# A change to a kernel

A Trainium2 kernel in raw Bass. Each change is traced through the code before it is run; then its result is given, and at the end why.

## The inputs

From the reference program:

~~~python
kernel_name = 'mk_cond_resid_d4_seqx_r8_704b70'
~~~

The reference program's inputs, by name, type and shape:

~~~text
x: float32 [8, 128, 512]
itok_B_0_7: int32 [8]
itok_B_0_2: int32 [8]
itok_Bx16_0_63: int32 [8, 16]
itok_B_207_1644: int32 [8]
itok_B_0_23: int32 [8]
L0_cond_W: float32 [512, 512]
L0_cond_Wr: float32 [8, 512]
L0_cond_A: float32 [8, 16, 512]
L0_cond_B: float32 [8, 512, 16]
L1_cond_W: float32 [512, 512]
L1_cond_lora_A: float32 [5, 512, 32]
L1_cond_lora_B_w: float32 [512, 32]
L2_cond_Wq: float32 [4096, 512]
L2_cond_Wk: float32 [1024, 512]
L2_cond_Wv: float32 [1024, 512]
L2_cond_Wo: float32 [512, 4096]
L2_cond_q_norm_w: float32 [128]
L2_cond_k_norm_w: float32 [128]
L2_cond_k_cache: float32 [64, 32, 8, 128]
L2_cond_v_cache: float32 [64, 32, 8, 128]
L3_cond_W: float32 [512, 512]
L3_cond_b: float32 [512]
L3_cond_lora_As: float32 [32, 512, 16]
L3_cond_lora_Bs: float32 [32, 16, 512]
~~~

## The kernel

This version passes the check below. Parts that the changes do not touch are left out, as marked.

~~~python
from contextlib import ExitStack
import numpy as np
import concourse.bass as bass
from concourse import mybir
FP32 = mybir.dt.float32
FP32R = mybir.dt.float32r
BF16 = mybir.dt.bfloat16
I32 = mybir.dt.int32
U32 = mybir.dt.uint32
ALU = mybir.AluOpType
ACT = mybir.ActivationFunctionType
B, T, DM = 8, 128, 512
P = 128
KC = DM // P
E, R0 = 8, 16
R1, R3 = 32, 16
HQ, HK, D = 32, 8, 128
REP = HQ // HK
PAGES, PSIZE, NPP = 64, 32, 16
L = NPP * PSIZE
NK = L + T
KT = NK // P
KCT = L // P
N_IT = HK * B
EPS = 1e-6
LANG_BIAS, SCALING0, SCALING1, SCALING3 = 5.0, 2.0, 0.5, 2.0
MASKED = -1e30
# ... lines 28 to 36 stand in the diff
C3 = float(np.float32(TWO_PI - C1 - C2))
ROUND = float(1.5 * 2**23)
PI_BELOW = float(np.float32(3.1415925))
def ge(eng, sem, value):
    if isinstance(value, int) and value <= 0:
        return
    eng.wait_ge(sem, value)
def wait_apart(eng, sem, value, passed):
    eng.wait_ge(sem, value)
    if not isinstance(value, int):
        eng.sem_inc(passed, 1)
def matmul3(pe, out, lhs, rhs, start, stop):
    pe.matmul(out, lhs[0], rhs[0], start=start, stop=False)
    pe.matmul(out, lhs[0], rhs[1], start=False, stop=False)
    return pe.matmul(out, lhs[1], rhs[0], start=False, stop=stop)
def f32(ap):
    return ap.bitcast(FP32)
def build(nc, x, xT, W, a1, b1, a3, b3, bcat0, bias3, kv_cache, table, q_w, k_w, inv_freq, ids, out):
    ctx = ExitStack()
    with ctx:
        def sb(name, shape, dt=FP32):
            return ctx.enter_context(nc.sbuf_tensor(name, shape, dt))
        def sem(name):
            return ctx.enter_context(nc.semaphore(name))
        resid = sb("resid", [P, B, DM])
        xTr = sb("xTr", [P, B, KC, T])
        WH = sb("WH", [P, 2 * WG], FP32R)
        WL = sb("WL", [P, 2 * WG], FP32R)
        Wraw = sb("Wraw", [P, WPIECE])
        ident = sb("ident", [P, P])
        tabs = sb("tabs", [P, B, 4, D])
        mask_all = sb("mask_all", [P, B, L], BF16)
        mask = sb("mask", [P, NK], BF16)
        adapters = sb("adapters", [P, B * KC * R1])
        adapter_rows = sb("adapter_rows", [P, 2 * B + 1], U32)
        select = sb("select", [P, 2, B])
        chosen = sb("chosen", [P, 2])
        key_rows = sb("key_rows", [P, N_IT * KCT], U32)
        rows = sb("rows", [P, KCT], U32)
        biasb = sb("biasb", [P, DM])
        neg_half = sb("neg_half", [P, 8])
        XH = sb("XH", [P, KC, T], FP32R)
        XL = sb("XL", [P, KC, T], FP32R)
        KV = sb("KV", [P, KT, 2 * D])
        VH = sb("VH", [P, KT, D], FP32R)
        VL = sb("VL", [P, KT, D], FP32R)
        KTH = sb("KTH", [P, NK], FP32R)
        KTL = sb("KTL", [P, NK], FP32R)
        QTH = sb("QTH", [P, REP * T], FP32R)
        QTL = sb("QTL", [P, REP * T], FP32R)
        rt1 = sb("rt1", [P, (REP + 1) * D])
        rt2 = sb("rt2", [P, (REP + 1) * D])
        roped = sb("roped", [P, (REP + 1) * D])
        knew = sb("knew", [P, D])
        S = sb("S", [P, REP, NK])
        PH = sb("PH", [P, 3, REP * T], FP32R)
        PL = sb("PL", [P, 3, REP * T], FP32R)
        OH = sb("OH", [P, REP * T], FP32R)
        OL = sb("OL", [P, REP * T], FP32R)
# ... lines 96 to 103 left out
        SP = [ctx.enter_context(nc.psum_tensor(f"SP{i}", [P, 1024], FP32)) for i in range(2)]
        PP = [ctx.enter_context(nc.psum_tensor(f"PP{i}", [P, 512], FP32)) for i in range(2)]
        MA = ctx.enter_context(nc.psum_tensor("MA", [P, 512], FP32))
        MB = ctx.enter_context(nc.psum_tensor("MB", [P, 512], FP32))
        def wcol(piece):
            return ((piece + NPIECE) % (2 * NPIECE)) * WPIECE
        passed = sem("passed")
        def piece_col(i):
            return ((i + 2 * NPIECE) % (2 * NPIECE)) * WPIECE
        def split(eng, hi, lo, src, hi_done, count):
            eng.tensor_scalar(hi, src, 1.0, 1.0, ALU.mult, ALU.mult).then_inc(hi_done, 1)
            wait_apart(eng, hi_done, count, passed)
            return eng.tensor_tensor(lo, src, f32(hi), ALU.subtract)
# ... lines 117 to 393 stand in the diff
        nc.gpsimd.indirect_dma_start(v["adapters"][:, b * n:(b + 1) * n], None, a_rows, bass.IndirectOffsetOnAxis(
            ap=v["adapter_rows"][:, layer * B + b:layer * B + b + 1], axis=0)).then_inc(loaded, 16)
    if layer:
        nc.gpsimd.indirect_dma_start(v["adapters"][:, B * n:B * n + DM], None, v["b3"], bass.IndirectOffsetOnAxis(
            ap=v["adapter_rows"][:, 2 * B:2 * B + 1], axis=0)).then_inc(loaded, 16)
def over_batches(eng, body):
    half = B // 2
    body(0, 0, 0)
    body(1, 1, half)
    with eng.Fori(1, half - 1) as m:
        body(2 * m, 0, m)
        body(2 * m + 1, 1, m + half)
    body(B - 2, 0, half - 1)
# ... lines 407 to 412 stand in the diff
    SP, PP, MT = v["SP"], v["PP"], (v["MA"], v["MB"])
    kv = v["KV"][:, :, :].rearrange("p a b -> p (a b)")
    S = v["S"]
    select = v["select"][:, layer, :]
    groups = B * rank // P
    n = KC * rank
# ... lines 419 to 421 left out
    Braw = v["adapters"][:, B * n:B * n + DM] if layer else kv[:, 0:DM]
    flat = lambda t: v[t][:, :, :].rearrange("p a b -> p (a b)")[:, 0:KC * P]
    hi_lo = [(v["QTH"][:, :], v["QTL"][:, :]), (flat("VH"), flat("VL"))][0:groups]
    A = [[t.rearrange("p (c r) -> p c r", c=KC) for t in pair] for pair in hi_lo]
    A4 = [[t.rearrange("p (c b r) -> p c b r", c=KC, b=per) for t in pair] for pair in hi_lo]
    BH, BL = v["PH"][:, 0, :], v["PL"][:, 0, :]
    X = [[t[:, :, :].rearrange("p c t -> p (c t)") for t in (XH, XL)], [v[t][:, 0:DM] for t in ("KTH", "KTL")]]
    xs = [S[:, u, 0:DM] for u in range(2)]
    y = [S[:, 2 + u, 0:DM] for u in range(2)]
# ... lines 431 to 439 stand in the diff
    def row(b):
        return resid[:, bass.ds(b, 1), :].rearrange("p a d -> p (a d)")
# ... lines 442 to 468 stand in the diff
                if exists(k - 2):
                    ge(act, xT_done, k - 1)
                    ge(act, y_done, k - 1)
                act.activation(xs[u], row(b), ACT.Copy).then_inc(x_copied, 1)
            def high_xT(k, u):
                act.wait_ge(xT_done, k + 1)
                ge(act, base_done, k - 1)
                act.activation(X[u][0], MT[u][:, :], ACT.Copy).then_inc(xT_high, 1)
            def high_low(k, u):
# ... lines 478 to 480 left out
                act.activation(low[u][0], PP[u][:, 0:T], ACT.Copy, scale=chosen[:, u:u + 1]).then_inc(low_high, 1)
            def keep_yT(k, u, b):
                act.wait_ge(yT_done, k + 1)
                act.activation(xTr[:, bass.ds(b, 1), :, :].rearrange("p a c t -> p (a c t)"), SP[u][:, DM:2 * DM],
                               ACT.Copy).then_inc(yT_kept, 1)
            def step(k, u, b):
                high_low(k, u)
# ... lines 488 to 496 stand in the diff
            for g in range(groups):
                act.activation(A4[g][0], Araw[g], ACT.Copy).then_inc(ab_high, 1)
            high_xT(0, 0)
            if not last_layer:
                act.wait_ge(b_loaded, 16 * per)
            act.activation(BH, Braw, ACT.Copy).then_inc(ab_high, 1)
# ... lines 503 to 506 left out
        def _(dve):
            def choose(k, u, b):
                dve.tensor_copy(chosen[:, u:u + 1], select[:, bass.ds(b, 1)]).then_inc(chosen_done, 1)
# ... lines 510 to 516 left out
            def add(k, u):
                dve.wait_ge(base_done, k + 1)
                if last_layer:
                    dve.wait_ge(x_biased, k + 1)
                    ge(dve, stored[u], 16 * (k // 2))
                else:
                    ge(dve, y_kept, k - 1)
                    ge(dve, yT_done, k - 1)
                    dve.wait_ge(x_copied, k + 1)
                dve.tensor_tensor(y[u], SP[u][:, 0:DM], xo[u] if last_layer else xs[u], ALU.add).then_inc(y_done, 1)
# ... lines 527 to 533 stand in the diff
            for g in range(groups):
                dve.wait_ge(ab_high, g + 1)
                dve.tensor_tensor(A4[g][1], Araw[g], f32(A4[g][0]), ALU.subtract).then_inc(ab_split, 1)
            low_xT(0, 0)
            dve.wait_ge(ab_high, groups + 1)
            dve.tensor_tensor(BL, Braw, f32(BH), ALU.subtract).then_inc(ab_split, 1)
            over_batches(dve, step)
        @block.tensor
        def _(pe):
# ... lines 543 to 554 left out
            def x_of(u, c):
                return X[u][0][:, c * T:(c + 1) * T], X[u][1][:, c * T:(c + 1) * T]
# ... lines 557 to 564 left out
            def times_w(k, u, chunks):
                if chunks[0] == 0:
                    ge(pe, y_done, k - 1)
                for c in chunks:
                    at = wbase + c * DM
                    matmul3(pe, SP[u][:, 0:DM], x_of(u, c), (WH[:, at:at + DM], WL[:, at:at + DM]), c == 0, False)
            def times_b(k, u):
                pe.wait_ge(low_split, k + 1)
                if isinstance(k, int) and k == 0:
                    pe.wait_ge(ab_split, groups + 1)
                matmul3(pe, SP[u][:, 0:DM], low[u], (BH, BL), False, True).then_inc(base_done, 1)
            def step(k, u, b):
                times_a(k, u)
                times_w(k, u, range(KC // 2))
                if exists(k + 1):
                    transpose_x(k + 1, 1 - u)
                times_w(k, u, range(KC // 2, KC))
                if not last_layer and exists(k - 1):
                    transpose_y(k - 1, 1 - u)
                times_b(k, u)
# ... lines 585 to 588 left out
def attention(nc, sem, v):
    (resid, xTr, XH, XL, WH, WL, Wraw, ident, tabs, mask_all, mask, KV, key_rows, rows, VH, VL, KTH, KTL, QTH, QTL, rt1, rt2,
     roped, knew, S, PH, PL, OH, OL, squares, ssq, var, rstd, mx, nbias, rsum, rinv, SP, PP, MA, MB,
     neg_half) = (v[k] for k in (
         "resid xTr XH XL WH WL Wraw ident tabs mask_all mask KV key_rows rows VH VL KTH KTL QTH QTL rt1 rt2 "
         "roped knew S PH PL OH OL squares ssq var rstd mx nbias rsum rinv SP PP MA MB neg_half").split())
    kv_cache, W = v["kv_cache"], v["W"]
# ... lines 596 to 610 left out
    with nc.Block() as block:
        @block.sync
        def _(sp):
            def load_piece(i):
                p = i + NPIECE
                sp.dma_start(Wraw[:, :], W[bass.ds(p // NPIECE, 1), :, bass.ds((p % NPIECE) * WPIECE, WPIECE)]
                             .rearrange("g p n -> p (g n)")).then_inc(w_loaded, 16)
# ... lines 618 to 748 left out
        def _(dve):
# ... lines 750 to 753 left out
            def rope_mults(j, at, n, src, table, read):
                wide = [P, n, D]
                x3 = src.rearrange("p (h d) -> p h d", h=n)
                for k, t in enumerate((rt1, rt2)):
                    last = dve.tensor_tensor(t[:, at:at + n * D].rearrange("p (h d) -> p h d", h=n), x3,
# ... lines 759 to 982 left out
def kernel(**inputs):
    import concourse.bacc as bacc
    from concourse.bass_utils import run_bass_kernel_spmd
    a = {k: np.asarray(x) for k, x in inputs.items()}
    def chunks(w):
# ... lines 988 to 994 stand in the diff
    W[HK + 1, :, W_BASE3:] = chunks(a["L3_cond_W"]).reshape(P, -1)
    for g in range(HK):
        rows = slice(g * REP * D, (g + 1) * REP * D)
        kv = np.concatenate([a["L2_cond_Wk"][g * D:(g + 1) * D], a["L2_cond_Wv"][g * D:(g + 1) * D]], 0)
        W[g + 1, :, W_Q:W_KV] = chunks(a["L2_cond_Wq"][rows]).reshape(P, -1)
# ... lines 1000 to 1029 left out
~~~

## The check

Each version is built for the chip and then run in the instruction-level simulator with its race detector on. The run must end, and the outputs must be finite and agree with the reference within bounds. A version can fail by a data race, a semaphore race, a deadlock, NaN or inf, wrong values, a read of memory that it has not written, or a refusal by the build. The simulator fills memory that was never written with NaN and refuses most reads of bytes that still belong to an earlier tile. The race detector takes semaphore waits and drains, with what follows from them, as order. Queue order serves between TensorE's matmuls and transposes, except in the row-tile case below; on another engine it does not order a compute instruction's write after an earlier compute instruction's read, whatever the distance. It also counts as data races, when nothing orders them, two engines on one PSUM bank and 32-partition quadrant, reads included; two matmuls from different row tiles of one tiling mode into one bank and quadrant; and two Pool instructions in which different Q7 cores both read or both write the same 16 partitions, the cores being counted from each operand's start partition. A wait on an engine's compute instruction covers its earlier compute instructions. Most reads of SBUF or PSUM bytes last written under another tensor's name are refused, padding included.

## Change 1, to the kernel above

~~~diff
--- before.py
+++ after.py
@@ -28,9 +28,9 @@
 WG = 5120
 NPIECE = 8
 WPIECE = WG // NPIECE
+AR = E * R0 + E
 W_Q, W_KV, W_O = 0, KC * REP * D, KC * (REP * D + 2 * D)
-W_BASE0, W_AR, W_BASE1, W_BASE3 = 0, KC * DM, W_O, W_O
-AR = E * R0 + E
+W_AR, W_BASE0, W_BASE1, W_BASE3 = 0, KC * AR, W_O, W_O
 TWO_PI = 2 * np.pi
 C1 = 6.28125
 C2 = float(np.float32(int((TWO_PI - C1) * 2.0**21) / 2.0**21))
@@ -117,277 +117,312 @@
         def low_part(lo, hi, src):
             return nc.gpsimd.tensor_tensor(lo, src, f32(hi), ALU.subtract)
         adapters1_in, adapters3_in = sem("adapters1_in"), sem("adapters3_in")
-        setup(nc, sem, locals())
         layer0(nc, sem, locals())
         lora_layer(nc, sem, locals(), "l1", 0, R1, W_BASE1 + WG, adapters1_in, 16 * B, None)
         attention(nc, sem, locals())
         lora_layer(nc, sem, locals(), "l3", 1, R3, W_BASE3, adapters3_in, 16 * (B + 1), out)
-def setup(nc, sem, v):
-    ident, tabs, mask_all, mask, neg_half, WH, WL, Wraw = (
-        v[k] for k in ("ident", "tabs", "mask_all", "mask", "neg_half", "WH", "WL", "Wraw"))
-    ang, turns, red = (v["S"][:, i, 0:B * D // 2].rearrange("p (b f) -> p b f", b=B) for i in range(3))
-    cosv = v["S"][:, 3, 0:B * D // 2].rearrange("p (b f) -> p b f", b=B)
-    sinv = v["rt2"][:, 0:B * D // 2].rearrange("p (b f) -> p b f", b=B)
-    redc = v["roped"][:, 0:B * D // 2].rearrange("p (b f) -> p b f", b=B)
-    keyno = v["rt1"][:, 0:L]
-    invf = v["knew"][:, 0:D // 2]
-    qw, kw = v["rt1"][:, 512:640], v["KV"][:, 0, 0:D]
-    seqi = v["KV"][:, 1, 0:B].bitcast(I32)
-    seqf, pos, tokno, key_in_page = (v["KV"][:, 2, 16 * i:16 * i + B] for i in range(4))
-    adapter_i = v["KV"][:, 1, 32:32 + 2 * B].bitcast(I32)
-    adapter_f, picked = v["KV"][:, 1, 64:64 + 2 * B], v["KV"][:, 1, 96:96 + B]
-    slot, batch_in_4 = (v["KV"][:, 1, 112 + 16 * i:112 + 16 * i + n] for i, n in ((0, 2), (1, B)))
-    b_row, batch_no = v["KV"][:, 1, 144:145], v["KV"][:, 1, 160:160 + B]
-    pages_i = v["KV"][:, 3, 0:B * KCT].bitcast(I32)
-    pages, first_rows = (v["KV"][:, 4, 32 * i:32 * i + B * KCT] for i in range(2))
-    loaded, w_loaded, const, w_high, w_low, step, sin_done, cos_done, tok_in, pages_in, rows_found = (
-        sem(f"setup_{n}") for n in ("loaded", "w_loaded", "const", "w_high", "w_low", "step", "sin", "cos", "tok", "pages", "rows"))
-    ids = v["ids"]
-    n_ids = 2 * B
+def layer0(nc, sem, v):
+    ident, tabs, mask_all, mask, neg_half, WH, WL, Wraw, resid, xTr, XH, XL, KV, S, select = (v[k] for k in (
+        "ident tabs mask_all mask neg_half WH WL Wraw resid xTr XH XL KV S select").split())
+    SP, PP, MT, rt1, rt2, roped, knew = v["SP"], v["PP"], (v["MA"], v["MB"]), v["rt1"], v["rt2"], v["roped"], v["knew"]
+    NH = E * R0
+    flat_tabs = tabs[:, :, :, :].rearrange("p b n d -> p (b n d)")
+    third = (KC * AR + KC * DM) // 2
+    ends = [0, third, 2 * third, 3 * third, 3 * third + WPIECE, WG]
+    part_raw = [flat_tabs[:, 0:third], flat_tabs[:, third:2 * third], flat_tabs[:, 2 * third:3 * third], Wraw[:, :],
+                v["adapters"][:, 0:ends[5] - ends[4]]]
+    w = WG
+    part_hi_lo = [(WH[:, w + ends[i]:w + ends[i + 1]], WL[:, w + ends[i]:w + ends[i + 1]]) for i in range(5)]
+    def pairs(t):
+        return t.rearrange("p (b f) -> p b f", b=B)
+    N2 = B * D // 2
+    ang, turns, red, cosv = (pairs(S[:, i, 0:N2]) for i in range(4))
+    Braw = S[:, :, N2:N2 + P]
+    sinv, redc = pairs(rt2[:, 0:N2]), pairs(roped[:, 0:N2])
+    keyno = rt1[:, 0:L]
+    invf = knew[:, 0:D // 2]
+    qw, kw = rt1[:, 512:640], KV[:, 0, 0:D]
+    ids_i, ids_f = KV[:, 1, 0:4 * B].bitcast(I32), KV[:, 1, 32:32 + 4 * B]
+    adapter_f, seqf, lang = ids_f[:, 0:2 * B], ids_f[:, 2 * B:3 * B], ids_f[:, 3 * B:4 * B]
+    picked, slot, b_row, batch_in_side, batch_no = (
+        KV[:, 1, 64 + 16 * i:64 + 16 * i + n] for i, n in enumerate((B, 2, 1, B, B)))
+    pos, tokno, key_in_page = (KV[:, 2, 16 * i:16 * i + B] for i in range(3))
+    pages_i = KV[:, 3, 0:B * KCT].bitcast(I32)
+    pages, first_rows = (KV[:, 4, 32 * i:32 * i + B * KCT] for i in range(2))
+    enum, lang_bias = rt2[:, 512:512 + B * E], roped[:, 512:512 + B * E]
+    all8 = lambda t: t.rearrange("p (b e) -> p b e", b=B)
+    small = [[KV[:, 0, 128 + 64 * u + 8 * i:136 + 64 * u + 8 * i] for i in range(8)] for u in range(2)]
+    diff, ediff, esum, w0, w1 = ([KV[:, 2, 128 + 8 * u + i:129 + 8 * u + i] for u in range(2)] for i in range(5))
+    hg = [KV[:, 3 + u, 128:128 + NH] for u in range(2)]
+    X = [[t[:, :, :].rearrange("p c t -> p (c t)") for t in (XH, XL)], [v[t][:, 0:DM] for t in ("KTH", "KTL")]]
+    H = [(v["OH"][:, u * NH:(u + 1) * NH], v["OL"][:, u * NH:(u + 1) * NH]) for u in range(2)]
+    BH, BL = v["PH"][:, 0, :], v["PL"][:, 0, :]
+    names = ("const ids_in invf_in norms_in x0T_in xT_in x_in pages_in b_in zeros part_high part_split b_high b_split "
+             "trig angles sines misc rows_found x_high x_split routed base logits top place diff exp index w0 w1 g gated hT "
+             "hT_high hT_split lora added").split()
+    (const, ids_in, invf_in, norms_in, x0T_in, xT_in, x_in, pages_in, b_in, zeros, part_high, part_split, b_high,
+     b_split, trig, angles, sines, misc, rows_found, x_high, x_split, routed, base_done, logits_done, top_done, place_done,
+     diff_done, exp_done, index_done, w0_done, w1_done, g_done, gated, hT_done, hT_high, hT_split, lora_done, added) = (
+         sem(f"l0_{n}") for n in names)
+    part_in = [sem(f"l0_part{i}_in") for i in range(5)]
+    N_CONST = 5 + P // PSIZE
+    exists = step_exists
+    def batch(t, b):
+        return t[:, bass.ds(b, 1), :].rearrange("p a d -> p (a d)")
+    def batch_xT(b):
+        return xTr[:, bass.ds(b, 1), :, :].rearrange("p a c t -> p (a c t)")
     with nc.Block() as block:
         @block.sync
         def _(sp):
+            sp.dma_start(ids_i, v["ids"].partition_broadcast(P)).then_inc(ids_in, 16)
+            for i in range(5):
+                sp.dma_start(part_raw[i], v["W"][0, :, ends[i]:ends[i + 1]]).then_inc(part_in[i], 16)
+                if i == 1:
+                    sp.dma_start(Braw, v["bcat0"].rearrange("k (a n) -> k a n", a=REP)).then_inc(b_in, 16)
             for q in range(P // PSIZE):
                 sp.dma_start(pages_i[q * PSIZE:(q + 1) * PSIZE, :], v["table"][q, :].partition_broadcast(PSIZE))\
                     .then_inc(pages_in, 16)
-            for i in range(NPIECE):
-                if i:
-                    sp.wait_ge(w_low, i)
-                sp.dma_start(Wraw[:, :], v["W"][0, :, i * WPIECE:(i + 1) * WPIECE]).then_inc(w_loaded, 16)
-            sp.wait_ge(w_loaded, 16 * NPIECE)
-            sp.wait_ge(pages_in, 16 * P // PSIZE)
         @block.scalar
         def _(act):
-            for dst, src in (
-                (seqi, ids[n_ids:n_ids + B].partition_broadcast(P)),
-                (invf, v["inv_freq"].partition_broadcast(P)),
-                (qw, v["q_w"].partition_broadcast(P)),
-                (kw, v["k_w"].partition_broadcast(P)),
-                (v["xTr"][:, :, :, :], v["xT"]),
-                (v["resid"][:, :, :], v["x"].rearrange("b t d -> t b d")),
-                (v["biasb"][:, :], v["bias3"].partition_broadcast(P)),
-                (adapter_i, ids[0:n_ids].partition_broadcast(P)),
-            ):
-                act.dma_start(dst, src).then_inc(loaded, 16)
-            act.wait_ge(step, 8)
-            act.activation(sinv, red, ACT.Sin).then_inc(sin_done, 1)
-            act.wait_ge(step, 12)
-            act.activation(cosv, redc, ACT.Sin).then_inc(cos_done, 1)
-            act.wait_ge(loaded, 16 * 8)
+            def high_x(k, u, b):
+                ge(act, base_done, k - 1)
+                act.activation(X[u][0], batch_xT(b), ACT.Copy).then_inc(x_high, 1)
+            def high_part(i):
+                act.wait_ge(part_in[i], 16)
+                act.activation(part_hi_lo[i][0], part_raw[i], ACT.Copy).then_inc(part_high, 1)
+            def high_h(k, u):
+                act.wait_ge(hT_done, k + 1)
+                ge(act, lora_done, k - 1)
+                act.activation(H[u][0], MT[u][:, 0:NH], ACT.Copy).then_inc(hT_high, 1)
+            def step(k, u, b):
+                if past_first(k) and exists(k + 1):
+                    high_x(k + 1, 1 - u, batch_after(u, b))
+                act.wait_ge(diff_done, k + 1)
+                act.activation(ediff[u], diff[u], ACT.Exp).then_inc(exp_done, 1)
+                if exists(k - 1):
+                    high_h(k - 1, 1 - u)
+            act.dma_start(invf, v["inv_freq"].partition_broadcast(P)).then_inc(invf_in, 16)
+            act.dma_start(xTr[:, 0, :, :], v["xT"][:, 0, :, :]).then_inc(x0T_in, 16)
+            act.dma_start(xTr[:, 1:B, :, :], v["xT"][:, 1:B, :, :]).then_inc(xT_in, 16)
+            act.wait_ge(x0T_in, 16)
+            high_x(0, 0, 0)
+            high_part(0)
+            high_part(1)
+            act.dma_start(resid[:, :, :], v["x"].rearrange("b t d -> t b d")).then_inc(x_in, 16)
+            for dst, src in ((qw, v["q_w"]), (kw, v["k_w"]), (v["biasb"][:, :], v["bias3"])):
+                act.dma_start(dst, src.partition_broadcast(P)).then_inc(norms_in, 16)
+            act.wait_ge(xT_in, 16)
+            high_x(1, 1, B // 2)
+            act.wait_ge(b_in, 16)
+            act.activation(BH.rearrange("p (a n) -> p a n", a=REP), Braw, ACT.Copy).then_inc(b_high, 1)
+            for i in range(2, 5):
+                high_part(i)
+            act.wait_ge(angles, 1)
+            act.activation(sinv, red, ACT.Sin).then_inc(sines, 1)
+            act.activation(cosv, redc, ACT.Sin).then_inc(sines, 1)
+            over_batches(act, step)
+            high_h(B - 1, 1)
+            act.wait_ge(norms_in, 48)
         @block.gpsimd
         def _(pool):
-            pool.iota(keyno, pattern=[[1, L]], base=0, channel_multiplier=0,
-                      allow_small_or_imprecise_dtypes=True).then_inc(const, 1)
-            pool.iota(tokno[:, 0:1], pattern=[[0, 1]], base=0, channel_multiplier=1,
-                      allow_small_or_imprecise_dtypes=True).then_inc(const, 1)
-            pool.iota(batch_no, pattern=[[1, B]], base=0, channel_multiplier=0,
-                      allow_small_or_imprecise_dtypes=True).then_inc(const, 1)
-            pool.iota(batch_in_4, pattern=[[0, B * R1 // P], [1, P // R1]], base=0, channel_multiplier=0,
-                      allow_small_or_imprecise_dtypes=True).then_inc(const, 1)
+            def iota(out, pattern, per_partition):
+                pool.iota(out, pattern=pattern, base=0, channel_multiplier=per_partition,
+                          allow_small_or_imprecise_dtypes=True).then_inc(const, 1)
+            iota(tokno[:, 0:1], [[0, 1]], 1)
+            iota(enum, [[0, B], [1, E]], 0)
+            iota(batch_no, [[1, B]], 0)
+            iota(batch_in_side, [[0, B * R1 // P], [1, P // R1]], 0)
+            iota(keyno, [[1, L]], 0)
             for q in range(P // PSIZE):
-                pool.wait_ge(const, 4 + q)
-                pool.iota(key_in_page[q * PSIZE:(q + 1) * PSIZE, 0:1], pattern=[[0, 1]], base=0, channel_multiplier=1,
-                          allow_small_or_imprecise_dtypes=True).then_inc(const, 1)
-            pool.wait_ge(const, 4 + P // PSIZE)
-            pool.memset(ident[:, :], 0.0).then_inc(tok_in, 1)
-            wait_apart(pool, tok_in, 1, v["passed"])
+                pool.wait_ge(const, 5 + q)
+                iota(key_in_page[q * PSIZE:(q + 1) * PSIZE, 0:1], [[0, 1]], 1)
+            pool.wait_ge(const, N_CONST)
+            pool.memset(ident[:, :], 0.0).then_inc(zeros, 1)
+            pool.wait_ge(zeros, 1)
             pool.affine_select(out=ident[:, :], in_=ident[:, :], compare_op=ALU.not_equal, fill=1.0, base=0,
-                               pattern=[[-1, P]], channel_multiplier=1)
+                               pattern=[[-1, P]], channel_multiplier=1).then_inc(zeros, 1)
             pool.memset(neg_half[:, :], -0.5)
             pool.memset(mask[:, :], 0.0)
-            for i in range(NPIECE):
-                wait_apart(pool, w_loaded, 16 * (i + 1), v["passed"])
-                c = v["wcol"](i)
-                v["split"](pool, WH[:, c:c + WPIECE], WL[:, c:c + WPIECE], Wraw[:, :], w_high, i + 1).then_inc(w_low, 1)
+            for i in range(2, 5):
+                wait_apart(pool, part_high, i + 1, v["passed"])
+                v["low_part"](part_hi_lo[i][1], part_hi_lo[i][0], part_raw[i]).then_inc(part_split, 1)
             pool.wait_ge(rows_found, 1)
+            pool.wait_ge(part_split, 5)
             load_adapters(nc, v, 0, v["a1"], R1, v["adapters1_in"])
+            pool.wait_ge(norms_in, 48)
+            pool.wait_ge(sines, 2)
+            full = [P, B, 2, D // 2]
+            for n, (t, norm) in enumerate(((cosv, qw), (sinv, qw), (cosv, kw), (sinv, kw))):
+                pool.tensor_tensor(tabs[:, :, n, :].rearrange("p b (a f) -> p b a f", a=2),
+                                   t.unsqueeze(2).broadcast_to(full),
+                                   norm.rearrange("p (a f) -> p a f", a=2).unsqueeze(1).broadcast_to(full), ALU.mult)
         @block.vector
         def _(dve):
-            count = [0]
-            def done(ins):
-                count[0] += 1
-                ins.then_inc(step, 1)
-                dve.wait_ge(step, count[0])
-            half = [P, B, D // 2]
-            dve.wait_ge(loaded, 16 * 8)
-            dve.wait_ge(const, 4 + P // PSIZE)
-            done(dve.tensor_copy(seqf, seqi))
-            done(dve.tensor_scalar(pos, seqf, tokno[:, 0:1], None, ALU.add))
-            done(dve.tensor_tensor(ang, pos.unsqueeze(2).broadcast_to(half), invf.unsqueeze(1).broadcast_to(half),
-                                   ALU.mult))
-            done(dve.tensor_scalar(turns, ang, float(1 / TWO_PI), ROUND, ALU.mult, ALU.add))
-            done(dve.tensor_scalar(turns, turns, ROUND, None, ALU.subtract))
-            done(dve.scalar_tensor_tensor(out=red, in0=turns, scalar=-C1, in1=ang, op0=ALU.mult, op1=ALU.add))
-            done(dve.scalar_tensor_tensor(out=ang, in0=turns, scalar=-C2, in1=red, op0=ALU.mult, op1=ALU.add))
-            done(dve.scalar_tensor_tensor(out=red, in0=turns, scalar=-C3, in1=ang, op0=ALU.mult, op1=ALU.add))
-            done(dve.tensor_scalar(redc, red, float(np.pi / 2), None, ALU.add))
-            done(dve.tensor_scalar(turns, redc, PI_BELOW, -TWO_PI, ALU.is_gt, ALU.mult))
-            done(dve.tensor_tensor(redc, redc, turns, ALU.add))
-            done(dve.tensor_scalar(redc, redc, PI_BELOW, -PI_BELOW, ALU.min, ALU.max))
-            dve.wait_ge(sin_done, 1)
-            dve.wait_ge(cos_done, 1)
-            full = [P, B, 2, D // 2]
-            for n, (trig, w) in enumerate(((cosv, qw), (sinv, qw), (cosv, kw), (sinv, kw))):
-                dve.tensor_tensor(tabs[:, :, n, :].rearrange("p b (a f) -> p b a f", a=2),
-                                  trig.unsqueeze(2).broadcast_to(full),
-                                  w.rearrange("p (a f) -> p a f", a=2).unsqueeze(1).broadcast_to(full), ALU.mult)
-            dve.wait_ge(pages_in, 16 * P // PSIZE)
-            done(dve.tensor_copy(pages, pages_i))
-            done(dve.tensor_scalar(first_rows, pages, float(PSIZE), key_in_page[:, 0:1], ALU.mult, ALU.add))
-            for g in range(HK):
-                dve.tensor_scalar(v["key_rows"][:, g * B * KCT:(g + 1) * B * KCT], first_rows,
-                                  float(g * PAGES * PSIZE), None, ALU.add)
-            select = v["select"]
-            done(dve.tensor_copy(adapter_f, adapter_i))
-            for i, r in enumerate((R1, R3)):
-                dve.tensor_scalar(slot[:, i:i + 1], tokno[:, 0:1], 1.0 / r, -(r - 1) / (2 * r), ALU.mult, ALU.add)
-            done(dve.tensor_scalar(v["adapter_rows"][:, 0:2 * B], adapter_f, float(P), tokno[:, 0:1], ALU.mult, ALU.add))
-            done(dve.tensor_scalar(slot, slot, ROUND, None, ALU.add))
-            done(dve.tensor_scalar(slot, slot, ROUND, None, ALU.subtract))
-            done(dve.tensor_scalar(select[:, 1, :], batch_no, slot[:, 1:2], None, ALU.is_equal))
-            dve.tensor_tensor_reduce(out=picked, in0=select[:, 1, :], in1=adapter_f[:, B:2 * B], scale=1.0, scalar=0.0,
-                                     op0=ALU.mult, op1=ALU.add, accum_out=b_row).then_inc(step, 1)
-            count[0] += 1
-            dve.wait_ge(step, count[0])
-            done(dve.tensor_scalar(b_row, b_row, slot[:, 1:2], None, ALU.subtract))
-            done(dve.tensor_scalar(v["adapter_rows"][:, 2 * B:2 * B + 1], b_row, float(R3), tokno[:, 0:1],
-                                   ALU.mult, ALU.add))
-            done(dve.tensor_scalar(select[:, 1, :], select[:, 1, :], SCALING3, None, ALU.mult))
-            done(dve.tensor_scalar(select[:, 0, :], batch_in_4, slot[:, 0:1], SCALING1, ALU.is_equal, ALU.mult))
-            dve.sem_inc(rows_found, 1)
+            count = {trig: 0, misc: 0}
+            def done(ins, chain):
+                count[chain] += 1
+                ins.then_inc(chain, 1)
+                dve.wait_ge(chain, count[chain])
+            def reduce_angles():
+                half = [P, B, D // 2]
+                dve.wait_ge(ids_in, 16)
+                dve.wait_ge(const, N_CONST)
+                done(dve.tensor_copy(ids_f, ids_i), trig)
+                done(dve.tensor_scalar(pos, seqf, tokno[:, 0:1], None, ALU.add), trig)
+                dve.wait_ge(invf_in, 16)
+                done(dve.tensor_tensor(ang, pos.unsqueeze(2).broadcast_to(half),
+                                       invf.unsqueeze(1).broadcast_to(half), ALU.mult), trig)
+                done(dve.tensor_scalar(turns, ang, float(1 / TWO_PI), ROUND, ALU.mult, ALU.add), trig)
+                done(dve.tensor_scalar(turns, turns, ROUND, None, ALU.subtract), trig)
+                done(dve.scalar_tensor_tensor(out=red, in0=turns, scalar=-C1, in1=ang, op0=ALU.mult, op1=ALU.add), trig)
+                done(dve.scalar_tensor_tensor(out=ang, in0=turns, scalar=-C2, in1=red, op0=ALU.mult, op1=ALU.add), trig)
+                done(dve.scalar_tensor_tensor(out=red, in0=turns, scalar=-C3, in1=ang, op0=ALU.mult, op1=ALU.add), trig)
+                done(dve.tensor_scalar(redc, red, float(np.pi / 2), None, ALU.add), trig)
+                done(dve.tensor_scalar(turns, redc, PI_BELOW, -TWO_PI, ALU.is_gt, ALU.mult), trig)
+                done(dve.tensor_tensor(redc, redc, turns, ALU.add), trig)
+                dve.tensor_scalar(red, red, PI_BELOW, -PI_BELOW, ALU.min, ALU.max)
+                dve.tensor_scalar(redc, redc, PI_BELOW, -PI_BELOW, ALU.min, ALU.max).then_inc(angles, 1)
+            def find_rows():
+                for i, r in enumerate((R1, R3)):
+                    last = dve.tensor_scalar(slot[:, i:i + 1], tokno[:, 0:1], 1.0 / r, -(r - 1) / (2 * r),
+                                             ALU.mult, ALU.add)
+                done(last, misc)
+                done(dve.tensor_scalar(slot, slot, ROUND, None, ALU.add), misc)
+                done(dve.tensor_scalar(slot, slot, ROUND, None, ALU.subtract), misc)
+                dve.tensor_scalar(select[:, 0, :], batch_in_side, slot[:, 0:1], SCALING1, ALU.is_equal, ALU.mult)
+                done(dve.tensor_scalar(select[:, 1, :], batch_no, slot[:, 1:2], None, ALU.is_equal), misc)
+                done(dve.tensor_tensor_reduce(out=picked, in0=select[:, 1, :], in1=adapter_f[:, B:2 * B], scale=1.0,
+                                              scalar=0.0, op0=ALU.mult, op1=ALU.add, accum_out=b_row), misc)
+                dve.tensor_scalar(select[:, 1, :], select[:, 1, :], SCALING3, None, ALU.mult)
+                done(dve.tensor_scalar(b_row, b_row, slot[:, 1:2], None, ALU.subtract), misc)
+                dve.tensor_scalar(v["adapter_rows"][:, 2 * B:2 * B + 1], b_row, float(R3), tokno[:, 0:1],
+                                  ALU.mult, ALU.add)
+                dve.tensor_scalar(v["adapter_rows"][:, 0:2 * B], adapter_f, float(P), tokno[:, 0:1],
+                                  ALU.mult, ALU.add).then_inc(rows_found, 1)
+                dve.wait_ge(pages_in, 16 * P // PSIZE)
+                done(dve.tensor_copy(pages, pages_i), misc)
+                done(dve.tensor_scalar(first_rows, pages, float(PSIZE), key_in_page[:, 0:1], ALU.mult, ALU.add), misc)
+                for g in range(HK):
+                    dve.tensor_scalar(v["key_rows"][:, g * B * KCT:(g + 1) * B * KCT], first_rows,
+                                      float(g * PAGES * PSIZE), None, ALU.add)
+                done(dve.tensor_tensor(all8(lang_bias), all8(enum), lang.unsqueeze(2).broadcast_to([P, B, E]),
+                                       ALU.is_equal), misc)
+                done(dve.tensor_scalar(lang_bias, lang_bias, LANG_BIAS, None, ALU.mult), misc)
+            def low_part_of(i):
+                dve.wait_ge(part_high, i + 1)
+                dve.tensor_tensor(part_hi_lo[i][1], part_raw[i], f32(part_hi_lo[i][0]), ALU.subtract)\
+                    .then_inc(part_split, 1)
+            def low_x(k, u, b):
+                dve.wait_ge(x_high, k + 1)
+                dve.tensor_tensor(X[u][1], batch_xT(b), f32(X[u][0]), ALU.subtract).then_inc(x_split, 1)
+            def choose(k, u, b):
+                logit, top, place, place_f = (small[u][i] for i in range(4))
+                dve.wait_ge(routed, k + 1)
+                dve.tensor_tensor(logit, PP[u][:, NH:AR], lang_bias[:, bass.ds(b * E, E)], ALU.add)\
+                    .then_inc(logits_done, 1)
+                dve.wait_ge(logits_done, k + 1)
+                dve.max(top, logit).then_inc(top_done, 1)
+                dve.wait_ge(top_done, k + 1)
+                dve.tensor_tensor(diff[u], top[:, 1:2], top[:, 0:1], ALU.subtract).then_inc(diff_done, 1)
+                dve.max_index(place.bitcast(U32), top, logit).then_inc(place_done, 1)
+                dve.wait_ge(place_done, k + 1)
+                dve.tensor_copy(place_f, place.bitcast(U32)).then_inc(index_done, 1)
+            def gate(k, u):
+                place_f, g0, g1 = (small[u][i] for i in (3, 4, 5))
+                dve.wait_ge(exp_done, k + 1)
+                dve.tensor_scalar(esum[u], ediff[u], 1.0, None, ALU.add).then_inc(w0_done, 1)
+                dve.wait_ge(w0_done, 2 * k + 1)
+                dve.reciprocal(w0[u], esum[u]).then_inc(w0_done, 1)
+                dve.wait_ge(index_done, k + 1)
+                dve.wait_ge(w0_done, 2 * k + 2)
+                dve.tensor_tensor(w1[u], w0[u], ediff[u], ALU.mult).then_inc(w1_done, 1)
+                dve.tensor_scalar(g0, enum[:, 0:E], place_f[:, 0:1], w0[u], ALU.is_equal, ALU.mult)
+                dve.wait_ge(w1_done, k + 1)
+                dve.tensor_scalar(g1, enum[:, 0:E], place_f[:, 1:2], w1[u], ALU.is_equal, ALU.mult).then_inc(g_done, 1)
+                dve.wait_ge(g_done, 2 * k + 1)
+                dve.tensor_tensor(g0, g0, g1, ALU.add).then_inc(g_done, 1)
+                dve.wait_ge(g_done, 2 * k + 2)
+                ge(dve, hT_done, k - 1)
+                dve.scalar_tensor_tensor(out=hg[u].rearrange("p (e r) -> p e r", e=E),
+                                         in0=PP[u][:, 0:NH].rearrange("p (e r) -> p e r", e=E), scalar=SCALING0,
+                                         in1=g0.unsqueeze(2).broadcast_to([P, E, R0]), op0=ALU.mult,
+                                         op1=ALU.mult).then_inc(gated, 1)
+            def low_h(k, u):
+                dve.wait_ge(hT_high, k + 1)
+                dve.tensor_tensor(H[u][1], MT[u][:, 0:NH], f32(H[u][0]), ALU.subtract).then_inc(hT_split, 1)
+            def add(k, u, b):
+                dve.wait_ge(lora_done, k + 1)
+                dve.tensor_tensor(batch(resid, b), SP[u][:, 0:DM], batch(resid, b), ALU.add).then_inc(added, 1)
+            def step(k, u, b):
+                choose(k, u, b)
+                if past_first(k) and exists(k + 1):
+                    low_x(k + 1, 1 - u, batch_after(u, b))
+                gate(k, u)
+                if exists(k - 1):
+                    low_h(k - 1, 1 - u)
+                    if isinstance(k, int) and k == 1:
+                        dve.wait_ge(x_in, 16)
+                    add(k - 1, 1 - u, batch_before(u, b))
+            reduce_angles()
+            low_x(0, 0, 0)
+            low_part_of(0)
+            low_part_of(1)
+            low_x(1, 1, B // 2)
+            dve.wait_ge(b_high, 1)
+            dve.tensor_tensor(BL.rearrange("p (a n) -> p a n", a=REP), Braw,
+                              f32(BH).rearrange("p (a n) -> p a n", a=REP), ALU.subtract).then_inc(b_split, 1)
+            find_rows()
+            over_batches(dve, step)
+            low_h(B - 1, 1)
+            add(B - 1, 1, B - 1)
             for b in range(B):
                 dve.tensor_scalar(mask_all[:, b, :], keyno, seqf[:, b:b + 1], MASKED, ALU.is_ge, ALU.mult)
-def layer0(nc, sem, v):
-    resid, xTr, XH, XL, WH, WL, Wraw, ident = (v[k] for k in ("resid", "xTr", "XH", "XL", "WH", "WL", "Wraw", "ident"))
-    SP, PP, MA, MB = v["SP"], v["PP"], v["MA"], v["MB"]
-    NH = E * R0
-    h_all = v["S"][:, :, :].rearrange("p a b -> p (a b)")[:, 0:B * NH].rearrange("p (b n) -> p b n", b=B)
-    logits = v["rt1"][:, 0:B * E].rearrange("p (b e) -> p b e", b=B)
-    small = v["rt2"]
-    onehot, gates, g2, top, idf, enum = (
-        small[:, 64 * i:64 * i + B * E].rearrange("p (b e) -> p b e", b=B) for i in range(6))
-    topi = v["roped"][:, 0:B * E].bitcast(U32).rearrange("p (b e) -> p b e", b=B)
-    lang_i = v["roped"][:, 64:64 + B].bitcast(I32)
-    lang, diff, ediff, esum, w0, w1 = (v["roped"][:, 128 + 16 * i:128 + 16 * i + B] for i in range(6))
-    hg = v["knew"]
-    BH, BL = v["PH"][:, 0, :], v["PL"][:, 0, :]
-    Braw = v["KV"][:, :, :].rearrange("p a b -> p (a b)")[:, 0:DM]
-    HH, HL = v["OH"][:, 0:NH], v["OL"][:, 0:NH]
-    names = ("x_high", "x_split", "w_loaded", "w_high", "w_low", "base_done", "read", "loaded", "b_high", "b_split",
-             "enum", "step", "exp", "gated", "hT", "hT_high", "hT_split", "lora_done", "added")
-    (x_high, x_split, w_loaded, w_high, w_low, base_done, read, loaded, b_high, b_split,
-     enum_done, step, exp_done, gated, hT_done, hT_high, hT_split, lora_done, added) = (sem(f"l0_{n}") for n in names)
-    n_ids = 2 * B
-    w = WG
-    with nc.Block() as block:
-        @block.sync
-        def _(sp):
-            sp.dma_start(lang_i, v["ids"][n_ids + B:n_ids + 2 * B].partition_broadcast(P)).then_inc(loaded, 16)
-            sp.dma_start(Braw, v["bcat0"]).then_inc(loaded, 16)
-            for i in range(NPIECE):
-                if i:
-                    sp.wait_ge(w_low, i)
-                sp.dma_start(Wraw[:, :], v["W"][1, :, i * WPIECE:(i + 1) * WPIECE]).then_inc(w_loaded, 16)
-            sp.wait_ge(loaded, 32)
-        @block.gpsimd
-        def _(pool):
-            pool.iota(enum, pattern=[[0, B], [1, E]], base=0, channel_multiplier=0,
-                      allow_small_or_imprecise_dtypes=True).then_inc(enum_done, 1)
-            wait_apart(pool, loaded, 32, v["passed"])
-            v["split"](pool, BH, BL, Braw, b_high, 1).then_inc(b_split, 1)
-            with pool.Fori(0, B) as b:
-                wait_apart(pool, x_high, b + 1, v["passed"])
-                v["low_part"](XL[:, :, :], XH[:, :, :], xTr[:, bass.ds(b, 1), :, :]).then_inc(x_split, 1)
-                wait_apart(pool, w_high, b + 1, v["passed"])
-                v["low_part"](WL[:, bass.ds(b * WPIECE, WPIECE)], WH[:, bass.ds(b * WPIECE, WPIECE)], Wraw[:, :])\
-                    .then_inc(w_low, 1)
         @block.tensor
         def _(pe):
-            with pe.Fori(0, B) as b:
-                pe.wait_ge(x_split, b + 1)
-                pe.wait_ge(read, 2 * b)
+            def x_of(u, c):
+                return X[u][0][:, c * T:(c + 1) * T], X[u][1][:, c * T:(c + 1) * T]
+            def route(k, u):
+                pe.wait_ge(x_split, k + 1)
+                ge(pe, gated, k - 1)
                 for c in range(KC):
-                    base = w + W_BASE0 + c * DM
-                    matmul3(pe, SP[0][:, 0:DM], (XH[:, c, :], XL[:, c, :]), (WH[:, base:base + DM], WL[:, base:base + DM]),
-                            c == 0, c == KC - 1)
-                for c in range(KC):
-                    ar = w + W_AR + c * AR
-                    last = matmul3(pe, SP[1][:, 0:AR], (XH[:, c, :], XL[:, c, :]), (WH[:, ar:ar + AR], WL[:, ar:ar + AR]),
-                                   c == 0, c == KC - 1)
-                last.then_inc(base_done, 1)
-            pe.wait_ge(b_split, 1)
-            with pe.Fori(0, B) as b:
-                pe.wait_ge(gated, b + 1)
-                pe.transpose(PP[0][:, 0:P], hg[:, :], ident[:, :]).then_inc(hT_done, 1)
-                pe.wait_ge(hT_split, b + 1)
-                pe.wait_ge(added, b)
-                matmul3(pe, SP[0][:, 0:DM], (HH, HL), (BH, BL), True, True).then_inc(lora_done, 1)
-        @block.scalar
-        def _(act):
-            with act.Fori(0, B) as b:
-                act.wait_ge(base_done, b)
-                act.activation(XH[:, :, :].rearrange("p c t -> p (c t)"),
-                               xTr[:, bass.ds(b, 1), :, :].rearrange("p a c t -> p (a c t)"), ACT.Copy)\
-                    .then_inc(x_high, 1)
-                act.wait_ge(w_loaded, 16 * b + 16)
-                act.activation(WH[:, bass.ds(b * WPIECE, WPIECE)], Wraw[:, :], ACT.Copy).then_inc(w_high, 1)
-            act.wait_ge(step, 5)
-            act.activation(ediff, diff, ACT.Exp).then_inc(exp_done, 1)
-            with act.Fori(0, B) as b:
-                act.wait_ge(hT_done, b + 1)
-                act.activation(HH, PP[0][:, 0:P], ACT.Copy).then_inc(hT_high, 1)
-        @block.vector
-        def _(dve):
-            with dve.Fori(0, B) as b:
-                dve.wait_ge(base_done, b + 1)
-                row = resid[:, bass.ds(b, 1), :].rearrange("p a d -> p (a d)")
-                dve.tensor_tensor(row, SP[0][:, 0:DM], row, ALU.add).then_inc(read, 1)
-                hl = h_all[:, bass.ds(b, 1), :].rearrange("p a d -> p (a d)")
-                dve.tensor_copy(hl, SP[1][:, 0:NH])
-                dve.tensor_copy(logits[:, bass.ds(b, 1), :].rearrange("p a d -> p (a d)"), SP[1][:, NH:AR])\
-                    .then_inc(read, 1)
-            dve.wait_ge(read, 2 * B)
-            dve.wait_ge(loaded, 32)
-            dve.wait_ge(enum_done, 1)
-            count = [0]
-            def done(ins):
-                count[0] += 1
-                ins.then_inc(step, 1)
-                dve.wait_ge(step, count[0])
-            all8 = [P, B, E]
-            done(dve.tensor_copy(lang, lang_i))
-            done(dve.tensor_tensor(onehot, enum, lang.unsqueeze(2).broadcast_to(all8), ALU.is_equal))
-            done(dve.scalar_tensor_tensor(out=logits, in0=onehot, scalar=LANG_BIAS, in1=logits, op0=ALU.mult,
-                                          op1=ALU.add))
-            for b in range(B):
-                ins = dve.max(top[:, b, :], logits[:, b, :])
-            done(ins)
-            done(dve.tensor_tensor(diff, top[:, :, 1], top[:, :, 0], ALU.subtract))
-            for b in range(B):
-                ins = dve.max_index(topi[:, b, :], top[:, b, :], logits[:, b, :])
-            done(ins)
-            dve.tensor_copy(idf, topi)
-            dve.wait_ge(exp_done, 1)
-            done(dve.tensor_scalar(esum, ediff, 1.0, None, ALU.add))
-            done(dve.reciprocal(w0, esum))
-            done(dve.tensor_tensor(w1, w0, ediff, ALU.mult))
-            dve.tensor_tensor(gates, enum, idf[:, :, 0:1].broadcast_to(all8), ALU.is_equal)
-            done(dve.tensor_tensor(g2, enum, idf[:, :, 1:2].broadcast_to(all8), ALU.is_equal))
-            done(dve.tensor_tensor(gates, gates, w0.unsqueeze(2).broadcast_to(all8), ALU.mult))
-            done(dve.tensor_tensor(g2, g2, w1.unsqueeze(2).broadcast_to(all8), ALU.mult))
-            done(dve.tensor_tensor(gates, gates, g2, ALU.add))
-            done(dve.tensor_scalar(gates, gates, SCALING0, None, ALU.mult))
-            with dve.Fori(0, B) as b:
-                dve.wait_ge(hT_done, b)
-                dve.tensor_tensor(hg[:, :].rearrange("p (e r) -> p e r", e=E),
-                                  h_all[:, bass.ds(b, 1), :].rearrange("p a (e r) -> p (a e) r", e=E),
-                                  gates[:, bass.ds(b, 1), :].rearrange("p a e -> p (a e)").unsqueeze(2)
-                                  .broadcast_to([P, E, R0]), ALU.mult).then_inc(gated, 1)
-                dve.wait_ge(hT_high, b + 1)
-                dve.tensor_tensor(HL, PP[0][:, 0:P], f32(HH), ALU.subtract).then_inc(hT_split, 1)
-                dve.wait_ge(lora_done, b + 1)
-                row = resid[:, bass.ds(b, 1), :].rearrange("p a d -> p (a d)")
-                dve.tensor_tensor(row, SP[0][:, 0:DM], row, ALU.add).then_inc(added, 1)
+                    at = w + W_AR + c * AR
+                    last = matmul3(pe, PP[u][:, 0:AR], x_of(u, c), (WH[:, at:at + AR], WL[:, at:at + AR]), c == 0,
+                                   c == KC - 1)
+                last.then_inc(routed, 1)
+            def times_w(k, u, chunks):
+                if chunks[0] == 0:
+                    ge(pe, added, k - 1)
+                for c in chunks:
+                    at = w + W_BASE0 + c * DM
+                    last = matmul3(pe, SP[u][:, 0:DM], x_of(u, c), (WH[:, at:at + DM], WL[:, at:at + DM]), c == 0, False)
+                if chunks[-1] == KC - 1:
+                    last.then_inc(base_done, 1)
+            def transpose_h(k, u):
+                pe.wait_ge(gated, k + 1)
+                ge(pe, hT_split, k - 1)
+                if isinstance(k, int) and k == 0:
+                    pe.wait_ge(zeros, 2)
+                pe.transpose(MT[u][:, 0:NH], hg[u], ident[:, :]).then_inc(hT_done, 1)
+            def times_b(k, u):
+                pe.wait_ge(hT_split, k + 1)
+                if isinstance(k, int) and k == 0:
+                    pe.wait_ge(b_split, 1)
+                matmul3(pe, SP[u][:, 0:DM], H[u], (BH, BL), False, True).then_inc(lora_done, 1)
+            def step(k, u, b):
+                if isinstance(k, int) and k == 0:
+                    pe.wait_ge(part_split, 1)
+                route(k, u)
+                if isinstance(k, int) and k == 0:
+                    pe.wait_ge(part_split, 2)
+                times_w(k, u, range(KC // 2))
+                if exists(k - 1):
+                    transpose_h(k - 1, 1 - u)
+                times_w(k, u, range(KC // 2, KC))
+                if exists(k - 1):
+                    times_b(k - 1, 1 - u)
+            over_batches(pe, step)
+            transpose_h(B - 1, 1)
+            times_b(B - 1, 1)
 def load_adapters(nc, v, layer, a_rows, rank, loaded):
     n = KC * rank
     for b in range(B):
@@ -407,6 +442,12 @@
     body(B - 1, 1, B - 1)
 def step_exists(k):
     return not isinstance(k, int) or 0 <= k < B
+def past_first(k):
+    return not isinstance(k, int) or k > 0
+def batch_after(u, b):
+    return b + B // 2 if u == 0 else b - B // 2 + 1
+def batch_before(u, b):
+    return b + B // 2 - 1 if u == 0 else b - B // 2
 def lora_layer(nc, sem, v, name, layer, rank, wbase, loaded, n_loads, out):
     resid, xTr, XH, XL, WH, WL, ident, chosen = (
         v[k] for k in ("resid", "xTr", "XH", "XL", "WH", "WL", "ident", "chosen"))
@@ -431,9 +472,11 @@
     xo = [kv[:, u * DM:(u + 1) * DM] for u in range(2)]
     low = [(v["OH"][:, u * T:(u + 1) * T], v["OL"][:, u * T:(u + 1) * T]) for u in range(2)]
     names = ("ab_high", "ab_split", "x_copied", "x_biased", "xT", "xT_high", "xT_split", "low", "chosen",
-             "low_high", "low_split", "base", "y", "yT", "yT_kept", "y_kept", "stored0", "stored1", "b_loaded")
+             "low_high", "low_split", "base", "y", "yT", "yT_kept", "y_kept", "stored0", "stored1", "b_loaded",
+             "w_loaded", "w_high", "w_split")
     (ab_high, ab_split, x_copied, x_biased, xT_done, xT_high, xT_split, low_done, chosen_done,
-     low_high, low_split, base_done, y_done, yT_done, yT_kept, y_kept, stored0, stored1, b_loaded) = (sem(f"{name}_{m}") for m in names)
+     low_high, low_split, base_done, y_done, yT_done, yT_kept, y_kept, stored0, stored1, b_loaded, w_loaded,
+     w_high, w_split) = (sem(f"{name}_{m}") for m in names)
     stored = stored0, stored1
     last_layer = out is not None
     exists = step_exists
@@ -442,27 +485,36 @@
     with nc.Block() as block:
         @block.sync
         def _(sp):
-            def step(k, u, b):
+            def load_piece(k, u, b):
+                ge(sp, w_split, k)
+                sp.dma_start(v["Wraw"][:, :], v["W"][1, :, bass.ds(k * WPIECE, WPIECE)]).then_inc(w_loaded, 16)
+            def store(k, u, b):
                 sp.wait_ge(y_done, k + 1)
                 sp.dma_start(out[bass.ds(b, 1), :, :].rearrange("a t d -> (a t) d"), y[u])\
                     .then_inc(stored[u], 16)
             if last_layer:
-                over_batches(sp, step)
+                over_batches(sp, store)
                 for u in range(2):
                     sp.wait_ge(stored[u], 16 * B // 2)
             else:
                 for q in range(per):
                     sp.dma_start(Braw[q * rank:(q + 1) * rank, :], v["b1"]).then_inc(b_loaded, 16)
+                over_batches(sp, load_piece)
         @block.gpsimd
         def _(pool):
             def keep(k, u, b):
                 wait_apart(pool, y_done, k + 1, v["passed"])
                 pool.tensor_copy(row(b), y[u]).then_inc(y_kept, 1)
+            def split_and_keep(k, u, b):
+                wait_apart(pool, w_high, k + 1, v["passed"])
+                at = bass.ds(k * WPIECE, WPIECE)
+                v["low_part"](WL[:, at], WH[:, at], v["Wraw"][:, :]).then_inc(w_split, 1)
+                keep(k, u, b)
             def add_bias(k, u, b):
                 if exists(k - 2):
                     wait_apart(pool, y_done, k - 1, v["passed"])
                 pool.tensor_tensor(xo[u], row(b), v["biasb"][:, :], ALU.add).then_inc(x_biased, 1)
-            over_batches(pool, add_bias if last_layer else keep)
+            over_batches(pool, add_bias if last_layer else split_and_keep)
         @block.scalar
         def _(act):
             def copy_x(k, u, b):
@@ -488,9 +540,12 @@
                 if exists(k + 1):
                     high_xT(k + 1, 1 - u)
                 if not last_layer and exists(k - 1):
-                    keep_yT(k - 1, 1 - u, b + B // 2 - 1 if u == 0 else b - B // 2)
+                    keep_yT(k - 1, 1 - u, batch_before(u, b))
                 if exists(k + 2):
                     copy_x(k + 2, u, b + 1)
+                if not last_layer:
+                    act.wait_ge(w_loaded, 16 * k + 16)
+                    act.activation(WH[:, bass.ds(k * WPIECE, WPIECE)], v["Wraw"][:, :], ACT.Copy).then_inc(w_high, 1)
             copy_x(0, 0, 0)
             copy_x(1, 1, B // 2)
             act.wait_ge(loaded, n_loads)
@@ -527,7 +582,7 @@
             def step(k, u, b):
                 low_low(k, u)
                 if exists(k + 1):
-                    choose(k + 1, 1 - u, b + B // 2 if u == 0 else b - B // 2 + 1)
+                    choose(k + 1, 1 - u, batch_after(u, b))
                     low_xT(k + 1, 1 - u)
                 add(k, u)
             choose(0, 0, 0)
@@ -988,7 +1043,7 @@
         return w.T.reshape(-1, P, w.shape[0]).transpose(1, 0, 2)
     f = np.float32
     W = np.zeros((HK + 2, P, WG), f)
-    W[0, :, W_BASE0:W_AR] = chunks(a["L0_cond_W"]).reshape(P, -1)
+    W[0, :, W_BASE0:W_BASE0 + KC * DM] = chunks(a["L0_cond_W"]).reshape(P, -1)
     ar = np.concatenate([a["L0_cond_A"].reshape(E * R0, DM), a["L0_cond_Wr"]], 0)
     W[0, :, W_AR:W_AR + KC * AR] = chunks(ar).reshape(P, -1)
     W[0, :, W_BASE1:] = chunks(a["L1_cond_W"]).reshape(P, -1)
~~~

### Trace

1. The diff, in order.
 - Constants: `W_AR=0`, `W_BASE0=KC*AR=576`; `AR` moves up.
 - `setup` is removed and merged into a new pipelined `layer0`. It touches tabs, adapters and Wraw as staging, KV, S, rt1, rt2, roped, knew, PP, SP, MA and MB, and many `l0_` semaphores.
 - New helpers `past_first`, `batch_after`, `batch_before`.
 - `lora_layer`: three semaphores; W row 1 is now loaded and split during l1 by sync, scalar and gpsimd.
 - `choose` and `keep_yT` use the helpers. Host packing writes `W_BASE0:W_BASE0+KC*DM`.

2. Layout of W row 0. AR is 128+8+8=144 columns, since E*R0=128 plus E=8 gives 136.

3. Correction to step 2: `AR = E * R0 + E` is 128+8=136, so `KC*AR`=544 and `W_BASE0`=544. The base weights end at 544+2048=2592. `W_BASE1` is `W_O`=4*(512+256)=3072 and runs to 5120. Nothing overlaps, and the host slice has the 2048 columns of `chunks(L0_cond_W)`. `third`=2592//2=1296; `ends`=[0,1296,2592,3888,4528,5120]. Three thirds are 3888 of tabs' 4096 columns, piece 3 is 640 as Wraw, piece 4 is 592 of the adapters' 1024. Parts 0 and 1 hold exactly what layer 0 multiplies; the shapes close.

4. Are the small views disjoint and legal? KV is [128,5,256]. `small` with u=1, i=7 ends at 256 in row 0, above `kw` at 0:128. Row 1 ends at 64+64+8=136. Rows 3 and 4 keep `hg` at 128:256, away from the page tables below 64. S rows are 640 wide: angles take 0:512, `Braw` 512:640. `enum` is rt2 512:576, `lang_bias` roped 512:576. All fit. Each DVE instruction that reads PP, SP or MT has its other input in SBUF, which meets the Trainium skill's PSUM page rule of at most one PSUM tensor input. No Pool instruction names PSUM.

5. Staging reuse. Are tabs and adapters overwritten while still staging? Pool runs `pool.wait_ge(part_split, 5)` before `load_adapters` and before the tabs multiplies. Five increments exist in all: DVE for 0 and 1, Pool for 2, 3, 4. Each follows its scalar copy by `part_high`. At the full total every reader is finished, so this wait is sound.

6. The lower waits on that same semaphore. PE at k=0 runs `pe.wait_ge(part_split, 1)`, then `route`, then `pe.wait_ge(part_split, 2)`, then `times_w`. Which increments can meet them? DVE's `low_part_of(0)` and `low_part_of(1)` are the intended ones. Pool's loop is `for i in range(2, 5): wait_apart(pool, part_high, i + 1, ...)` then `low_part(...).then_inc(part_split, 1)`. The question is whether Pool's part 2 is forced after DVE's parts 0 and 1.

7. Trace of the two sides.
 - Scalar: `x0T_in`, high_x(0), high_part(0), high_part(1), then `xT_in`, high_x(1), `b_in`, B high, and high_part(2..4). high_x(1) calls `ge(act, base_done, 0)`, which emits no wait. No scalar wait up to high_part(4) names DVE's work; `angles` is waited only afterwards.
 - Pool: iotas, `const`, `zeros`, memsets, then `part_high >= 3`. No DVE semaphore there either.
 - Sync: the five part loads carry no wait at all.
 - DVE: `reduce_angles()` comes first, a chain of waited instructions gated by `ids_in`, `const` and `invf_in`; only then low_x(0) and the two low parts.
 So `part_high` can reach 3 and Pool can raise `part_split` to 1, even to 3, before DVE touches part 0.

8. Does another wait of PE restore the order? `route` waits `x_split >= 1`, given by `low_x(0)`, which DVE issues before `low_part_of(0)`; it says nothing of part 0. `gated` is skipped at k=0 (value -1). `part_split >= 2` can be met by one DVE increment plus one of Pool, or by two of Pool. So PE may read `WL[:, w+0:...]` before DVE's subtraction wrote it. The waits for 1 and 2 are thus each met by increments of two unordered engines. Whether a given schedule happens to come out right does not matter to a detector that takes only waits and drains, with what follows from them, as order. That is a finding.

9. Other semaphores with several incrementers: `pages_in` is waited at 64 of 64, `norms_in` at 48 of 48 by both Pool and scalar, `sines` at 2 of 2, each the full total. Each `part_in[i]` has a single DMA. `zeros`, `const`, `w0_done` and `g_done` each come from one engine, in chain. These close.

10. Pipeline checks. X[u] for k+1 is rewritten after `base_done >= k`, batch k-1's product, the same u. PP[u] at k waits `gated >= k-1`, after the logits and gate reads of k-2. `hg[u]` waits `hT_done >= k-1`. MT[u] is reused after `hT_split >= k-1`. SP[u] waits `added >= k-1`. For k=0, 2, 7 `batch_before` and `batch_after` give the usual 0,4,1,5 order. B is split before `times_b(0)` by `b_split`. No cycle: PE's route(1) needs only `x_split` 2, and DVE's add(0) comes after gate(1).

11. l1's pieces. Load k waits `w_split >= k`; scalar waits `w_loaded >= 16k+16`, Pool `w_high >= k+1`. The columns 0:5120 of WH are apart from l1's base at 8192 on. `keep` then waits `y_done`. One engine increments each; it closes. Whether the attention block's own semaphores fit beside the added ones stands in omitted lines.

12. Weighing. The layout, the reuse of staging and the k±1 pipeline hold. The shared counter `part_split` does not: its waits for 1 and 2 on PE can be met by Pool's increments in place of DVE's, with no order between the two on any path. The detector should meet this early in layer 0, as a semaphore race; the unordered read of WL behind it would be a data race as the second label.

Verdict before the run: it fails with a semaphore race (chance of passing: 6 in 100).

### Result

The version failed with a semaphore race.

~~~text
SemaphoreRace: Pool (I-186) increments semaphore 114:l0_part_split from 2 to 3 and is not ordered after PE (I-557)'s wait for it >= 1, which can be met by DVE (I-255) (incremented it to 1) and also by this update: on hardware the wait may pass after either.
~~~

## Trying a fix

Steps 6 to 8 found this fault. Pool I-186, which raises `l0_part_split` (114) from 2 to 3, is the `low_part` of part 2; PE I-557 is the wait for 1; DVE I-255 is `low_part_of(0)`. Pool must start counting only after both DVE increments, and one wait before its loop supplies that.

~~~diff
--- before.py
+++ after.py
@@ -244,4 +244,5 @@
             pool.memset(neg_half[:, :], -0.5)
             pool.memset(mask[:, :], 0.0)
+            pool.wait_ge(part_split, 2)
             for i in range(2, 5):
                 wait_apart(pool, part_high, i + 1, v["passed"])
~~~

Pool's three increments now follow both DVE increments, which are all that PE's waits for 1 and 2 count. The new wait can be met only by DVE, and the wait for 5 stays the full total. DVE needs from Pool only `const`, raised earlier, so no cycle arises, and no semaphore is added. The remaining risk is a second fault that the early stop hid, in layer 0's loop, l1's pieces or the omitted lines. Chance of passing: 82 in 100.

The patched version passed the check.

The pass confirms that ordering Pool's increments after both of DVE's ends the reported race, and that no other fault shows in this check; the patched version was not run on a chip. It cures the fault with more order than needed: the three subtractions of parts 2 to 4 do not depend on DVE's, and their overlap with `reduce_angles()` and DVE's two parts is given up. So the "must" of the try is too strong. A separate semaphore for Pool would keep the overlap, with the wait for 5 replaced by one wait for DVE's two increments and one for Pool's three.

## Why change 1 failed

The message names the missing order after the wait; the rule also allows a second order: an increment that a wait did not count, but that can meet it in place of a counted one, must be ordered after that wait, or after the increments that the wait counted. Pool's had neither order.

Before the change, layer 0's weights were split in `setup` by Pool alone, which raised `w_low`. `layer0` came in a later block, so PE needed no count for them.

On hardware, where this was not run, the results could be wrong: the code lets Pool's increments release PE while DVE has yet to write `WL` for part 0 or 1, and the Trainium skill's overview says engines synchronize only through semaphores.

The trace in hindsight. The verdict before the run was right. Steps 6 to 8 decided it and hold. Step 1's "`W_BASE0=KC*AR=576`" is false: 4*136=544. Step 2's "AR is 128+8+8=144 columns" is false: 128+8=136. Step 3 corrects both, and its ends recount correctly. The result bears out step 8, since DVE had made the count 1 in that run and the detector still failed it. The data race that step 12 puts behind it was not reported, and the patched version does not have it, since PE's waits for 1 and 2 can now be met only by DVE's increments. Step 11 leaves the attention block's semaphores to omitted lines.

To carry over. When a change splits a job between two engines that increment one semaphore, check each wait below the full total: if the other engine's increments can meet it, the wait does not show that the intended writer has finished.
